# A change to a kernel

A Trainium2 kernel in raw Bass. Each change is traced through the code before it is run; then its result is given, and at the end why.

## The inputs

From the reference program:

~~~python
kernel_name = 'mk_dlrm_tower_d1_rec_r8_c8d416'
~~~

The reference program's inputs, by name, type and shape:

~~~text
dense_ctx: float32 [512, 16]
ids: int32 [512, 39]
tbl_0: float32 [1000, 16]
tbl_1: float32 [1250, 16]
tbl_2: float32 [125000, 16]
tbl_3: float32 [1250, 16]
tbl_4: float32 [1000, 16]
tbl_5: float32 [1250, 16]
tbl_6: float32 [1250, 16]
tbl_7: float32 [125000, 16]
tbl_8: float32 [1250, 16]
tbl_9: float32 [125000, 16]
tbl_10: float32 [125000, 16]
tbl_11: float32 [125000, 16]
tbl_12: float32 [12500, 16]
tbl_13: float32 [1000, 16]
tbl_14: float32 [125000, 16]
tbl_15: float32 [125000, 16]
tbl_16: float32 [12500, 16]
tbl_17: float32 [1000, 16]
tbl_18: float32 [1250, 16]
tbl_19: float32 [125000, 16]
tbl_20: float32 [1250, 16]
tbl_21: float32 [125000, 16]
tbl_22: float32 [12500, 16]
tbl_23: float32 [1250, 16]
tbl_24: float32 [12500, 16]
tbl_25: float32 [125000, 16]
tbl_26: float32 [1000, 16]
tbl_27: float32 [1000, 16]
tbl_28: float32 [1250, 16]
tbl_29: float32 [1000, 16]
tbl_30: float32 [1250, 16]
tbl_31: float32 [12500, 16]
tbl_32: float32 [1000, 16]
tbl_33: float32 [1250, 16]
tbl_34: float32 [1000, 16]
tbl_35: float32 [125000, 16]
tbl_36: float32 [1000, 16]
tbl_37: float32 [1000, 16]
tbl_38: float32 [125000, 16]
W_top1: float32 [400, 512]
b_top1: float32 [512]
W_top2: float32 [512, 256]
b_top2: float32 [256]
W_top3: float32 [256, 1]
L0_rec_W0: float32 [128, 1521]
L0_rec_b0: float32 [128]
L0_rec_W1: float32 [128, 4992]
L0_rec_b1: float32 [128]
L0_rec_W2: float32 [128, 4992]
L0_rec_b2: float32 [128]
~~~

## The kernel

This version passes the check below. Parts that the changes do not touch are left out, as marked.

~~~python
from contextlib import ExitStack
import concourse.bass as bass
from concourse import mybir
ALU = mybir.AluOpType
ACT = mybir.ActivationFunctionType
AX_X = mybir.AxisListType.X
AX_XY = mybir.AxisListType.XY
F32 = mybir.dt.float32
F32R = mybir.dt.float32r
I32 = mybir.dt.int32
P = 128
B = 512
F = 39
D = 16
H = 128
TB = P // D
TILES = B // TB
QT = 4
QB = QT * TB
QN = QT * P
QUADS = TILES // QT
SHIFTS = (F + 1) // 2
SPC = 3
CHUNKS = -(-SHIFTS // SPC)
REP = SPC * F
XROWS = REP + CHUNKS - 1
FPG = P // QB
GATHERS = -(-F // FPG)
DG = 4
DI = D // DG
SIZES = [4, 4, 4, 4, 4, 4, 4, 4, 3, 4]
FIRST = [sum(SIZES[:g]) for g in range(len(SIZES))]
GROUPS = len(SIZES)
YBANKS = 5
KIND = "AADAADAADA"
DVE_GROUPS = [g for g in range(GROUPS) if KIND[g] == "D"]
ACT_GROUPS = [g for g in range(GROUPS) if KIND[g] == "A"]
DVE_STEPS = sum(SIZES[g] for g in DVE_GROUPS)
DVE_DONE = {g: sum(SIZES[x] for x in DVE_GROUPS if x <= g) for g in DVE_GROUPS}
ACT_STEPS = len(ACT_GROUPS)
SLOT = [4, 0, 6, 2, 8, 11, 13]
ADDED = [(0, 1), (2, 3)]
EARLY = slice(4, 10)
EARLY_FIRST = slice(0, 10)
LATE = [slice(10, 16), slice(11, 17)]
ACCS = [10, 16]
BIASED = 15
PAIRS = 17
REDUCTIONS = 2
MULTIPLIED_IN = {(0, 0): [2], (0, 1): [3], (1, 0): [4], (1, 1): [5], (2, 0): [6]}
MULTIPLIED_AHEAD = {(3, 1): [0, 1]}
GATHERED_IN = {(0, 1): range(0, 2), (1, 1): range(2, 4), (2, 1): range(4, 8), (3, 0): range(8, 9),
               (3, 1): range(9, GATHERS)}
REPEATED_IN = (1, 1)
TURNED_AFTER, KEPT_AFTER = (2, 4), (2, 6)
THIRD_TURNED_AFTER, THIRD_KEPT_AFTER = (2, 9), (3, 0)
SUMMED_AFTER = {(0, 2): 0, (0, 5): 1, (0, 8): 2, (1, 1): 3, (1, 8): 4, (2, 8): 5, (3, 2): 6}
SECOND_SUMMED_AFTER = {(1, 9): 0, (2, 1): 1, (2, 3): 2, (2, 5): 3, (2, 7): 4, (3, 0): 5, (3, 2): 6}
FIRST_SUMMED_AFTER = {2: [0], 3: [1], 4: [2], 5: [3], 6: [4], 7: [5, 6]}
SECOND_REGROUPED_AFTER, SECOND_TURNED_AFTER, SECOND_KEPT_AFTER = 3, 7, 7
SUM_D_AFTER = 6
MLP_AFTER = {(0, 3): (0, 0), (1, 3): (1, 0), (2, 3): (0, 1), (3, 3): (1, 1)}
TURNS = ([("w2", g) for g in range(GROUPS)] + [("w1", g) for g in range(4)] + [("w0", 0), ("w0", 1)]
         + [("w1", g) for g in range(4, GROUPS)] + [("dense", 0)])
SPLIT_TURNS = [n for n, (what, g) in enumerate(TURNS) if what == "w1"]
W0_PARTS = 3
W2_PARTS = GROUPS // 2
SYM = F + CHUNKS - 1
def wait(engine, semaphore, value):
    if value > 0:
        engine.wait_ge(semaphore, value)
def gather_rows(g):
    return QB * min(FPG, F - FPG * g)
def laid_through(q):
    return 16 * FPG * DG * (q - 1)
def chunk_rows(c):
    return F * sum(c + CHUNKS * a < SHIFTS for a in range(SPC))
def build(nc, dense_ctx, ids, bases, table, W_top1, b_top1, W_top2, b_top2, W_top3, W0, b0, W1, b1, W2, b2, out):
    K1 = W_top1.shape[0]
    M1 = W_top1.shape[1]
    M2 = W_top2.shape[1]
    C = dense_ctx.shape[1]
    MC1, MC2 = M1 // P, M2 // P
    w2t_dram = nc.dram_tensor("w2t_dram", (P, F * H), F32, kind="Internal").ap()
    with ExitStack() as ctx:
        def sb(name, shape, dt=F32):
            return ctx.enter_context(nc.sbuf_tensor(name, shape, dt))
        def sem(name):
            return ctx.enter_context(nc.semaphore(name))
        ps_y = ctx.enter_context(nc.psum_tensor("ps_y", [P, YBANKS, 512], F32))
        ps_x1 = ctx.enter_context(nc.psum_tensor("ps_x1", [P, 512], F32))
        ps_tr = ctx.enter_context(nc.psum_tensor("ps_tr", [P, 512], F32))
        ps_g = ctx.enter_context(nc.psum_tensor("ps_g", [P, 512], F32))
        ps_h1 = [ps_tr[:], ps_x1[:], ps_y[:, 0, :], ps_y[:, 1, :]]
        ps_r3 = ps_y[:, 2, :]
        ps_h2 = [ps_y[:, 3, :], ps_y[:, 4, :]]
        ps_out = ps_g[0:1, :]
        w1_hi = sb("w1_hi", [P, F * H], F32R)
        w1_lo = sb("w1_lo", [P, F * H], F32R)
        w0t = sb("w0t", [P, CHUNKS, H])
        g_all = sb("g_all", [P, F + 1, B])
        room = sb("room", [P, (CHUNKS + 3) * QN])
        bz = room[:, 0:CHUNKS * QN].rearrange("p (c n) -> p c n", n=QN)
        xa = room[:, CHUNKS * QN:(CHUNKS + 1) * QN]
        x0 = room[:, (CHUNKS + 1) * QN:(CHUNKS + 3) * QN].rearrange("p (a n) -> p a n", n=QN)
        w2t = room[:, 0:F * H]
        ids_all = sb("ids_all", [P, QUADS * GATHERS], I32)
        base = sb("base", [P, GATHERS], I32)
        index = sb("index", [P, 2, GATHERS], I32)
# ... lines 110 to 112 left out
        ident = sb("ident", [P, P])
        mask = sb("mask", [P, TB])
        x1_hi = sb("x1_hi", [P, 2, QN], F32R)
        x1_lo = sb("x1_lo", [P, 2, QN], F32R)
        xt = sb("xt", [P, 2, QT, F])
        bd = sb("bd", [P, 2, QT, F + 1, TB])
        prod = sb("prod", [P, PAIRS, H, 2])
        x2 = sb("x2", [P, 2, H])
        r1 = sb("r1", [P, B])
        dense_t = sb("dense_t", [C, B])
        wt2 = sb("wt2", [P, MC1, M2])
# ... lines 124 to 126 left out
        b02_sum = columns[:, 2:4]
        bt1 = columns[:, 4:4 + MC1]
        bt2 = columns[:, 4 + MC1:4 + MC1 + MC2]
        wt3 = columns[:, 4 + MC1 + MC2:]
        r3 = w0t[:].rearrange("p c h -> p (c h)")[:, 0:B]
        flat_prod = prod[:].rearrange("p n h l -> p (n h l)")
        y_row = flat_prod[:, 0:B]
        w0_sym = flat_prod[:, 0:CHUNKS * REP]
        wt1 = emb_room[:].rearrange("p (c m) -> p c m", m=M1)
        flat_g = g_all[:].rearrange("p j b -> p (j b)")
        w1_in = flat_g[:, 0:F * H]
        w2_in = flat_g[:, F * H:2 * F * H]
        w2_out = flat_g[:, 2 * F * H:3 * F * H]
        w0_in = flat_g[:, 3 * F * H + B:3 * F * H + B + F * F]
        dense_at = 3 * F * H + B + F * F
        dense_in = flat_g[:, dense_at:dense_at + B // P * C].rearrange("p (c d) -> p c d", d=C)
# ... lines 143 to 145 left out
        h1 = g_all
        h2 = g_all[:, MC1:MC1 + MC2, :]
# ... lines 148 to 150 left out
        w1_ld = [sem(f"w1_ld_{g}") for g in range(GROUPS)]
        w2_ld = [sem(f"w2_ld_{n}") for n in range(W2_PARTS)]
# ... lines 153 to 164 left out
        prep_tr, prep_act, prep_dve = sem("prep_tr"), sem("prep_act"), sem("prep_dve")
        w2_saved = sem("w2_saved")
        laid_out = sem("laid_out")
        emb_made = sem("emb_made")
        emb_turned, x0_made = sem("emb_turned"), sem("x0_made")
# ... lines 170 to 173 left out
        z_made, z_used = sem("z_made"), sem("z_used")
        x1_hi_made, x1_lo_made = sem("x1_hi_made"), sem("x1_lo_made")
        xt_turned, xt_made, bd_made = sem("xt_turned"), sem("xt_made"), sem("bd_made")
        y_made = sem("y_made")
        dve_step, act_step, pool_step = sem("dve_step"), sem("act_step"), sem("pool_step")
        reduced = sem("reduced")
        g_summed, g_kept = sem("g_summed"), sem("g_kept")
        late_w2, late_mlp = sem("late_w2"), sem("late_mlp")
        r1_made = sem("r1_made")
        r1_done, r3_summed, r3_made = sem("r1_done"), sem("r3_summed"), sem("r3_made")
        h1_summed, h1_made = sem("h1_summed"), sem("h1_made")
        h2_summed, h2_made = sem("h2_summed"), sem("h2_made")
        y_summed, y_out, stored = sem("y_summed"), sem("y_out"), sem("stored")
        block = ctx.enter_context(nc.Block())
        def share_rest(queue, a):
            at = -CHUNKS * a % F
            queue.dma_start(xa[F * a:F * (a + 1), P:], x0[at:at + F, 0, P:]).then_inc(first_shared, 16)
        def cut_rest(queue, c):
            n = chunk_rows(c)
            queue.dma_start(bz[0:n, c, P:], x0[c:c + n, 0, P:]).then_inc(first_window[c], 16)
# ... lines 194 to 200 left out
        def _(sp):
            def lay_out(q):
                wait(sp, gathered[q % 2], 16 * GATHERS * (q // 2 + 1))
                wait(sp, emb_turned, q)
                for f in range(FPG):
                    n = len(range(f, F, FPG))
                    src = rows[QB * f:QB * (f + 1), q % 2, 0:n, :]
                    for e in range(DG):
                        sp.dma_start(packed[QB * e:QB * (e + 1), f:F:FPG, :],
                                     src[:, :, DI * e:DI * (e + 1)]).then_inc(laid_out, 16)
            def share_rows(q, landed):
                wait(sp, z_made, CHUNKS * q)
                for a in range(SPC):
                    at = -CHUNKS * a % F
                    sp.dma_start(xa[F * a:F * (a + 1), :], x0[at:at + F, q % 2, :]).then_inc(landed, 16)
            def cut_window(q, c, landed):
                wait(sp, z_used, CHUNKS * (q - 1) + c + 1)
                n = chunk_rows(c)
                sp.dma_start(bz[0:n, c, :], x0[c:c + n, q % 2, :]).then_inc(landed, 16)
            sp.dma_start(ids_all[:], ids).then_inc(ids_ld, 16)
            sp.dma_start(dense_in, dense_ctx.rearrange("(c p) d -> p c d", p=P)).then_inc(dense_ld, 16)
            for dst, src in ((b0_col[:], b0), (b2_col[:], b2)):
                sp.dma_start(dst, src.rearrange("(c p) -> p c", p=P),
                             allow_slow_non_contiguous=True).then_inc(small_ld, 16)
            sp.dma_start(b1_row[:], b1.rearrange("(a h) -> a h", a=1).broadcast_to([P, H])).then_inc(small_ld, 16)
            for n in range(W2_PARTS):
                cols = slice(FIRST[2 * n] * H, (FIRST[2 * n + 1] + SIZES[2 * n + 1]) * H)
                sp.dma_start(w2_in[:, cols], W2[:, cols]).then_inc(w2_ld[n], 16)
            for g in range(GROUPS):
                cols = slice(FIRST[g] * H, (FIRST[g] + SIZES[g]) * H)
                sp.dma_start(w1_in[:, cols], W1[:, cols]).then_inc(w1_ld[g], 16)
            sp.wait_ge(x0_made, 1)
            for a in range(SPC):
                share_rest(sp, a)
            for c in range(1, CHUNKS, 2):
                cut_rest(sp, c)
            sp.wait_ge(prep_act, len(TURNS))
            sp.dma_start(w2t_dram, w2_out).then_inc(w2_saved, 16)
            for q in range(1, QUADS):
                sp.wait_ge(x0_made, q + 1)
                share_rows(q, shared[q % 2])
                for c in range(1, CHUNKS):
                    cut_window(q, c, cut[q % 2])
                if q + 1 < QUADS:
                    lay_out(q + 1)
                if q == 2:
                    for dst, src in ((bt1[:], b_top1), (bt2[:], b_top2)):
                        sp.dma_start(dst, src.rearrange("(c p) -> p c", p=P),
                                     allow_slow_non_contiguous=True).then_inc(late_mlp, 16)
                    sp.dma_start(wt3[:], W_top3.rearrange("(c p) a -> p (c a)", p=P),
                                 allow_slow_non_contiguous=True).then_inc(late_mlp, 16)
            sp.wait_ge(emb_turned, QUADS)
            sp.dma_start(wt1[:, 0:K1 // P, :],
                         W_top1[0:K1 // P * P, :].rearrange("(c p) m -> p c m", p=P)).then_inc(late_mlp, 16)
            sp.dma_start(wt1[0:C, K1 // P, :], W_top1[K1 // P * P:K1, :]).then_inc(late_mlp, 16)
            sp.dma_start(wt2[:], W_top2.rearrange("(c p) m -> p c m", p=P)).then_inc(late_mlp, 16)
            sp.wait_ge(w2_saved, 16)
            sp.wait_ge(z_used, CHUNKS * QUADS)
            sp.wait_ge(xt_turned, QUADS)
            sp.dma_start(w2t, w2t_dram).then_inc(late_w2, 16)
            sp.wait_ge(y_out, 1)
            sp.dma_start(out.rearrange("b a -> a b"), y_row[0:1, :]).then_inc(stored, 16)
            sp.wait_ge(stored, 16)
        @block.gpsimd
        def _(pool):
            def make_index(q):
                wait(pool, laid_out, laid_through(q - 2) if q > 3 else 0)
                if q == 2:
                    pool.wait_ge(regrouped_dve, 1)
                    pool.wait_ge(regrouped_act, 1)
                if q == 3:
                    pool.wait_ge(regrouped_pool, 1)
                    pool.wait_ge(regrouped_act, 2)
                nc.gpsimd.tensor_tensor(index[:, q % 2, :], ids_all[:, q * GATHERS:(q + 1) * GATHERS], base[:],
                                        ALU.add).then_inc(index_made, 1)
                wait(pool, index_made, q + 1)
# ... lines 277 to 353 left out
        def _(act):
# ... lines 355 to 359 left out
            def keep_x0(q):
                wait(act, z_made, CHUNKS * (q - 1))
                wait(act, emb_turned, q + 1)
                dst = x0[0:XROWS, q % 2, :].rearrange("p (t d b) -> p d t b", d=D, b=TB)
                src = ps_tr[0:XROWS].rearrange("p (d t b) -> p d t b", d=D, b=TB)
                nc.scalar.copy(dst, src).then_inc(x0_made, 1)
# ... lines 366 to 370 left out
            def keep_x1(q):
                wait(act, y_made, GROUPS * QT * (q - 1))
                wait(act, z_used, CHUNKS * (q + 1))
                nc.scalar.activation(x1_hi[:, q % 2, :], ps_x1[:], ACT.Identity,
                                     bias=b0_col[:, 0:1]).then_inc(x1_hi_made, 1)
            def keep_turn(n):
                act.wait_ge(prep_tr, n + 1)
                bank = ps_y[:, n % YBANKS, :]
                what, g = TURNS[n]
                if what in ("w1", "w2"):
                    cols = slice(FIRST[g] * H, (FIRST[g] + SIZES[g]) * H)
                    dst, src = (w1_hi if what == "w1" else w2_out)[:, cols], bank[:, 0:SIZES[g] * H]
                elif what == "w0":
                    c = 4 * g
                    full = [x for x in range(c, min(c + 4, CHUNKS)) if chunk_rows(x) == REP]
# ... lines 386 to 421 left out
            def scale(T, g):
                k = ACT_GROUPS.index(g)
                q, ti = T // QT, T % QT
                wait(act, reduced, REDUCTIONS * (T - 1) + (1 if k < 5 else 2))
                wait(act, y_made, GROUPS * T + g + 1)
                for m in range(SIZES[g]):
                    ins = nc.scalar.activation(prod[:, SLOT[k] + m // 2, :, m % 2], ps_y[:, g % YBANKS, m * H:(m + 1) * H],
                                               ACT.Copy, scale=xt[:, q % 2, ti, FIRST[g] + m:FIRST[g] + m + 1])
                ins.then_inc(act_step, 1)
            def keep_g(T):
                if T == 0:
                    act.wait_ge(w2_saved, 16)
                wait(act, g_summed, T + 1)
                src = ps_g[:, 0:(F + 1) * TB].rearrange("p (j b) -> p j b", b=TB)
                nc.scalar.copy(g_all[:, :, T * TB:(T + 1) * TB], src).then_inc(g_kept, 1)
            for T in range(TILES):
                q, ti = T // QT, T % QT
                if ti == 0:
                    act.wait_ge(xt_made, q + 1)
                for g in ACT_GROUPS:
                    scale(T, g)
# ... lines 443 to 456 left out
                        keep_x0(q + 2)
                    if g == 7 and T > 0:
                        keep_g(T - 1)
            keep_g(TILES - 1)
            act.wait_ge(bsum_made, 1)
            act.wait_ge(r3_summed, 1)
            nc.scalar.activation(r3, ps_r3, ACT.Identity, bias=b02_sum[:, 1:2]).then_inc(r3_made, 1)
            for m in range(MC1):
                act.wait_ge(h1_summed, m + 1)
                nc.scalar.activation(h1[:, m, :], ps_h1[m], ACT.Relu, bias=bt1[:, m:m + 1]).then_inc(h1_made, 1)
            for m in range(MC2):
                act.wait_ge(h2_summed, m + 1)
                nc.scalar.activation(h2[:, m, :], ps_h2[m], ACT.Relu, bias=bt2[:, m:m + 1]).then_inc(h2_made, 1)
            act.wait_ge(y_summed, 1)
            nc.scalar.copy(y_row[0:1, :], ps_out).then_inc(y_out, 1)
        @block.vector
        def _(dve):
            dve.wait_ge(ident_made, 1)
# ... lines 475 to 497 left out
            def sym_rows(at, chunks, n):
                src = sym[:, at:at + 1]
                return bass.AP(src.tensor, src.offset, [list(src.ap[0]), [F, chunks], [F + 1, n]])
# ... lines 501 to 506 left out
            def spread(q):
                wait(dve, g_summed, QT * (q - 1))
                wait(dve, xt_made, q + 1)
                src = ps_tr[:, 0:QT * (F + 1)].rearrange("p (t j) -> p t j", t=QT)[:, :, 0:F]
                nc.vector.tensor_tensor(bd[:, q % 2, :, 0:F, :],
                                        src[:, :, :, None].broadcast_to([P, QT, F, TB]),
                                        mask[:, None, None, :].broadcast_to([P, QT, F, TB]),
                                        ALU.mult).then_inc(bd_made, 1)
# ... lines 515 to 519 left out
            def sum_x1(q):
                nc.vector.tensor_reduce(r1[:, QB * q:QB * (q + 1)].rearrange("p (t b) -> p t b", b=TB),
                                        ps_x1[:].rearrange("p (t d b) -> p t b d", d=D, b=TB), AX_X,
                                        ALU.add).then_inc(r1_made, 1)
            for n in SPLIT_TURNS:
                what, g = TURNS[n]
                dve.wait_ge(prep_act, n + 1)
                cols = slice(FIRST[g] * H, (FIRST[g] + SIZES[g]) * H)
                nc.vector.tensor_tensor(w1_lo[:, cols], ps_y[:, n % YBANKS, 0:SIZES[g] * H], w1_hi[:, cols],
                                        ALU.subtract).then_inc(prep_dve, 1)
            dve.wait_ge(gathered[0], 16 * GATHERS)
            for f in range(FPG // 2):
# ... lines 532 to 565 left out
            def scale_and_sum(T, g):
                q, ti = T // QT, T % QT
                dve.wait_ge(y_made, GROUPS * T + g + 1)
                for m in range(SIZES[g]):
                    done = DVE_DONE[g] - SIZES[g] + m
                    a = prod[:, ACCS[T % 2], :, done % 2]
                    y = ps_y[:, g % YBANKS, m * H:(m + 1) * H]
                    x = xt[:, q % 2, ti, FIRST[g] + m:FIRST[g] + m + 1]
                    wait(dve, dve_step, DVE_STEPS * T + done - 1)
                    if done < 2:
                        ins = nc.vector.tensor_scalar(a, y, x, None, ALU.mult)
                    else:
                        ins = nc.vector.scalar_tensor_tensor(out=a, in0=y, scalar=x, in1=a, op0=ALU.mult, op1=ALU.add)
                    ins.then_inc(dve_step, 1)
# ... lines 580 to 585 left out
            def reduce_late(T):
                dve.wait_ge(act_step, ACT_STEPS * (T + 1))
                dve.wait_ge(dve_step, DVE_STEPS * (T + 1))
                dve.wait_ge(reduced, REDUCTIONS * T + 1)
                wait(dve, g_summed, T - 1)
                nc.vector.tensor_reduce(x2[:, T % 2, :], prod[:, LATE[T % 2]].rearrange("p n h l -> p h n l"), AX_XY,
                                        ALU.add).then_inc(reduced, 1)
# ... lines 593 to 595 left out
            for T in range(TILES):
# ... lines 597 to 617 left out
                scale_and_sum(T, DVE_GROUPS[2])
                if ti == 1 and q + 1 < QUADS:
                    spread(q + 1)
                if T == TILES - QT:
                    dve.wait_ge(bsum_made, 1)
                    dve.wait_ge(r1_made, QUADS)
                    nc.vector.tensor_scalar(r1[:], r1[:], b02_sum[:, 0:1], None, ALU.add).then_inc(r1_done, 1)
            reduce_late(TILES - 1)
        @block.tensor
        def _(pe):
            def turn_rows(q):
                pe.wait_ge(emb_made, q + 1)
                wait(pe, bd_made, q)
                for d in range(DI):
                    ins = nc.tensor.transpose(ps_tr[0:XROWS, d * P:(d + 1) * P], packed[:, :, d], ident[:])
                ins.then_inc(emb_turned, 1)
            def turn_x(q):
                pe.wait_ge(x0_made, q + 1)
                for t in range(QT):
                    ins = nc.tensor.transpose(ps_tr[:, t * (F + 1):t * (F + 1) + F],
                                              x0[0:F, q % 2, t * P:(t + 1) * P], ident[0:F, 0:F])
                ins.then_inc(xt_turned, 1)
            def layer0(q, c):
                r = chunk_rows(c)
                if c == 0:
                    wait(pe, x1_lo_made, q)
                    wait(pe, r1_made, q)
                pe.wait_ge(z_made, CHUNKS * q + c + 1)
                nc.tensor.matmul(ps_x1[:], w0t[0:r, c, :], bz[0:r, c, :], start=c == 0,
                                 stop=c == CHUNKS - 1).then_inc(z_used, 1)
            def turn_prep(n):
                if n >= YBANKS:
                    pe.wait_ge(prep_act, n - YBANKS + 1)
                    if n - YBANKS in SPLIT_TURNS:
                        pe.wait_ge(prep_dve, SPLIT_TURNS.index(n - YBANKS) + 1)
                bank = ps_y[:, n % YBANKS, :]
                what, g = TURNS[n]
                if what in ("w1", "w2"):
                    pe.wait_ge(w1_ld[g] if what == "w1" else w2_ld[g // 2], 16)
                if what in ("w1", "w2"):
                    src = w1_in if what == "w1" else w2_in
                    for m in range(SIZES[g]):
                        j = FIRST[g] + m
                        ins = nc.tensor.transpose(bank[:, m * H:(m + 1) * H], src[:, j * H:(j + 1) * H], ident[:])
                elif what == "w0":
                    pe.wait_ge(w0_summed, 1)
                    for c in range(4 * g, min(4 * g + 4, CHUNKS)):
# ... lines 665 to 702 left out
            def layer1(T, g):
                h, ti = T // QT % 2, T % QT
                n = slice(ti * P, (ti + 1) * P)
                before, t = (g - YBANKS, T) if g >= YBANKS else (g + YBANKS, T - 1)
                if KIND[before] == "D":
                    wait(pe, dve_step, DVE_STEPS * t + DVE_DONE[before])
                else:
                    wait(pe, act_step, ACT_STEPS * t + ACT_GROUPS.index(before) + 1)
                cols = slice(FIRST[g] * H, (FIRST[g] + SIZES[g]) * H)
                y = ps_y[:, g % YBANKS, 0:SIZES[g] * H]
                hi, lo = x1_hi[:, h, n], x1_lo[:, h, n]
                nc.tensor.matmul(y, hi, w1_hi[:, cols], start=True, stop=False)
                nc.tensor.matmul(y, hi, w1_lo[:, cols], start=False, stop=False)
                nc.tensor.matmul(y, lo, w1_hi[:, cols], start=False, stop=True).then_inc(y_made, 1)
            def known_mlp1(m, part):
                if (m, part) == (0, 0):
                    pe.wait_ge(late_mlp, 16 * 6)
                    pe.wait_ge(bd_made, QUADS)
                    pe.wait_ge(x1_lo_made, QUADS)
                    pe.wait_ge(r1_made, QUADS)
                if (m, part) == (0, 1):
                    pe.wait_ge(r1_done, 1)
                w, z = (wt1[0:C, 3, m * P:(m + 1) * P], dense_t[:]) if part == 0 else (wt1[:, 0, m * P:(m + 1) * P], r1[:])
                nc.tensor.matmul(ps_h1[m], w, z, start=part == 0, stop=False)
            def sum_d(T):
                pe.wait_ge(reduced, REDUCTIONS * (T + 1))
                pe.wait_ge(bd_made, T // QT + 1)
                wait(pe, g_kept, T)
                nc.tensor.matmul(ps_g[:, 0:(F + 1) * TB], x2[:, T % 2, :],
                                 bd[:, T // QT % 2, T % QT].rearrange("p j b -> p (j b)"),
                                 start=True, stop=True).then_inc(g_summed, 1)
            for T in range(TILES):
# ... lines 735 to 738 left out
                elif T == 1 or ti == 0:
                    pe.wait_ge(x1_lo_made, q + 1)
                for g in range(GROUPS):
                    layer1(T, g)
                    if nxt and (ti, g) == (1, 4):
                        turn_x(q + 1)
                    if g == SUM_D_AFTER and T > 0:
                        sum_d(T - 1)
                    if T == 0:
                        for c in FIRST_SUMMED_AFTER.get(g, ()):
# ... lines 749 to 753 left out
                    order = SUMMED_AFTER if q > 0 else SECOND_SUMMED_AFTER
                    if nxt and (ti, g) in order:
                        layer0(q + 1, order[ti, g])
                    if not nxt and (ti, g) in MLP_AFTER:
                        known_mlp1(*MLP_AFTER[ti, g])
            for m in range(2, MC1):
                if m == 2:
                    pe.wait_ge(dve_step, DVE_STEPS * (TILES - 1) + DVE_DONE[YBANKS])
                else:
                    pe.wait_ge(act_step, ACT_STEPS * (TILES - 1) + ACT_GROUPS.index(YBANKS + 1) + 1)
                for part in range(2):
                    known_mlp1(m, part)
            sum_d(TILES - 1)
            pe.wait_ge(late_w2, 16)
            pe.wait_ge(g_kept, TILES)
            pe.wait_ge(act_step, ACT_STEPS * TILES)
            for j in range(F):
                ins = nc.tensor.matmul(ps_r3, w2t[:, j * H:(j + 1) * H], g_all[:, j, :], start=j == 0, stop=j == F - 1)
            ins.then_inc(r3_summed, 1)
            for m in range(MC1):
                nc.tensor.matmul(ps_h1[m], wt1[:, 1, m * P:(m + 1) * P], g_all[:, F, :], start=False, stop=False)
            pe.wait_ge(r3_made, 1)
            for m in range(MC1):
                nc.tensor.matmul(ps_h1[m], wt1[:, 2, m * P:(m + 1) * P], r3, start=False,
                                 stop=True).then_inc(h1_summed, 1)
            for half in (range(MC1 - 1), range(MC1 - 1, MC1)):
                for m in range(MC2):
                    for c in half:
                        if m == 0:
                            pe.wait_ge(h1_made, c + 1)
                        ins = nc.tensor.matmul(ps_h2[m], wt2[:, c, m * P:(m + 1) * P], h1[:, c, :],
                                               start=c == 0, stop=c == MC1 - 1)
                    if MC1 - 1 in half:
                        ins.then_inc(h2_summed, 1)
            for m in range(MC2):
                pe.wait_ge(h2_made, m + 1)
                ins = nc.tensor.matmul(ps_out, wt3[:, m:m + 1], h2[:, m, :], start=m == 0, stop=m == MC2 - 1)
            ins.then_inc(y_summed, 1)
_TABLES = [f"tbl_{f}" for f in range(F)]
_REST = ["W_top1", "b_top1", "W_top2", "b_top2", "W_top3", "L0_rec_W0", "L0_rec_b0", "L0_rec_W1", "L0_rec_b1",
         "L0_rec_W2", "L0_rec_b2"]
def kernel(**inputs):
# ... lines 796 to 811 left out
    for name, a in laid_out.items():
        a = _np.ascontiguousarray(a)
        arrays[f"in_{name}"] = a
        aps[name] = nc.dram_tensor(f"in_{name}", a.shape, _mybir.dt.from_np(a.dtype), kind="ExternalInput").ap()
    out = nc.dram_tensor("out_y", (B, 1), F32, kind="ExternalOutput").ap()
# ... lines 817 to 820 left out
~~~

## The check

Each version is built for the chip and then run in the instruction-level simulator with its race detector on. The run must end, and the outputs must be finite and agree with the reference within bounds. A version can fail by a data race, a semaphore race, a deadlock, NaN or inf, wrong values, a read of memory that it has not written, or a refusal by the build. The simulator fills memory that was never written with NaN and refuses most reads of bytes that still belong to an earlier tile.

## Change 1, to the kernel above

~~~diff
--- before.py
+++ after.py
@@ -60,11 +60,22 @@
 SECOND_REGROUPED_AFTER, SECOND_TURNED_AFTER, SECOND_KEPT_AFTER = 3, 7, 7
 SUM_D_AFTER = 6
 MLP_AFTER = {(0, 3): (0, 0), (1, 3): (1, 0), (2, 3): (0, 1), (3, 3): (1, 1)}
-TURNS = ([("w2", g) for g in range(GROUPS)] + [("w1", g) for g in range(4)] + [("w0", 0), ("w0", 1)]
-         + [("w1", g) for g in range(4, GROUPS)] + [("dense", 0)])
+TURNS = ([("w1", g) for g in range(4)] + [("w0", 0), ("w0", 1)] + [("w1", g) for g in range(4, GROUPS)]
+         + [("dense", 0)])
+PREP_BANKS = YBANKS + 2
 SPLIT_TURNS = [n for n, (what, g) in enumerate(TURNS) if what == "w1"]
 W0_PARTS = 3
-W2_PARTS = GROUPS // 2
+W2_SIZE = 4
+W2_GROUPS = -(-F // W2_SIZE)
+W2_PARTS = W2_GROUPS // 2
+W2_TURNED_IN = {QT * (n // 2 + 1 + n % 2) + (0 if n % 2 else 3): n for n in range(W2_GROUPS)}
+W2_TURNED_AFTER = 4
+W2_SAVED_BEHIND = 4
+HALF = B // 2
+PAIR = 2
+STEPS = -(-F // PAIR)
+RING = 4
+H1_AFTER, H2_AFTER, OUT_AFTER = STEPS + 3, STEPS + 8, STEPS + 13
 SYM = F + CHUNKS - 1
 def wait(engine, semaphore, value):
     if value > 0:
@@ -81,7 +92,8 @@
     M2 = W_top2.shape[1]
     C = dense_ctx.shape[1]
     MC1, MC2 = M1 // P, M2 // P
-    w2t_dram = nc.dram_tensor("w2t_dram", (P, F * H), F32, kind="Internal").ap()
+    w2_dram = [nc.dram_tensor(f"w2_{what}_dram", (P, W2_GROUPS * W2_SIZE * H), F32, kind="Internal").ap()
+               for what in ("hi", "lo")]
     with ExitStack() as ctx:
         def sb(name, shape, dt=F32):
             return ctx.enter_context(nc.sbuf_tensor(name, shape, dt))
@@ -92,9 +104,11 @@
         ps_tr = ctx.enter_context(nc.psum_tensor("ps_tr", [P, 512], F32))
         ps_g = ctx.enter_context(nc.psum_tensor("ps_g", [P, 512], F32))
         ps_h1 = [ps_tr[:], ps_x1[:], ps_y[:, 0, :], ps_y[:, 1, :]]
-        ps_r3 = ps_y[:, 2, :]
-        ps_h2 = [ps_y[:, 3, :], ps_y[:, 4, :]]
+        ps_r3 = [ps_y[:, 2, 0:HALF], ps_y[:, 4, 0:HALF]]
+        ps_h2 = [[ps_y[:, 3, 0:HALF], ps_y[:, 3, HALF:]], [ps_y[:, 2, 0:HALF], ps_y[:, 3, 0:HALF]]]
         ps_out = ps_g[0:1, :]
+        def prep_bank(n):
+            return (ps_y[:, n % PREP_BANKS, :] if n % PREP_BANKS < YBANKS else (ps_x1, ps_g)[n % PREP_BANKS - YBANKS])
         w1_hi = sb("w1_hi", [P, F * H], F32R)
         w1_lo = sb("w1_lo", [P, F * H], F32R)
         w0t = sb("w0t", [P, CHUNKS, H])
@@ -103,7 +117,7 @@
         bz = room[:, 0:CHUNKS * QN].rearrange("p (c n) -> p c n", n=QN)
         xa = room[:, CHUNKS * QN:(CHUNKS + 1) * QN]
         x0 = room[:, (CHUNKS + 1) * QN:(CHUNKS + 3) * QN].rearrange("p (a n) -> p a n", n=QN)
-        w2t = room[:, 0:F * H]
+        w2_hi, w2_lo = w1_hi, w1_lo
         ids_all = sb("ids_all", [P, QUADS * GATHERS], I32)
         base = sb("base", [P, GATHERS], I32)
         index = sb("index", [P, 2, GATHERS], I32)
@@ -114,6 +128,8 @@
         mask = sb("mask", [P, TB])
         x1_hi = sb("x1_hi", [P, 2, QN], F32R)
         x1_lo = sb("x1_lo", [P, 2, QN], F32R)
+        g_hi = sb("g_hi", [P, RING, PAIR * HALF], F32R)
+        g_lo = [x[:, par, :] for par in range(2) for x in (x1_hi, x1_lo)]
         xt = sb("xt", [P, 2, QT, F])
         bd = sb("bd", [P, 2, QT, F + 1, TB])
         prod = sb("prod", [P, PAIRS, H, 2])
@@ -135,8 +151,10 @@
         wt1 = emb_room[:].rearrange("p (c m) -> p c m", m=M1)
         flat_g = g_all[:].rearrange("p j b -> p (j b)")
         w1_in = flat_g[:, 0:F * H]
-        w2_in = flat_g[:, F * H:2 * F * H]
-        w2_out = flat_g[:, 2 * F * H:3 * F * H]
+        w2_rows = W2_SIZE * H // HALF
+        def w2_home(low, g, n=1):
+            at = (0 if low else W2_GROUPS * w2_rows) + w2_rows * g
+            return g_all[:, at:at + w2_rows * n, HALF:]
         w0_in = flat_g[:, 3 * F * H + B:3 * F * H + B + F * F]
         dense_at = 3 * F * H + B + F * F
         dense_in = flat_g[:, dense_at:dense_at + B // P * C].rearrange("p (c d) -> p c d", d=C)
@@ -178,9 +196,12 @@
         dve_step, act_step, pool_step = sem("dve_step"), sem("act_step"), sem("pool_step")
         reduced = sem("reduced")
         g_summed, g_kept = sem("g_summed"), sem("g_kept")
-        late_w2, late_mlp = sem("late_w2"), sem("late_mlp")
+        w2_turned, w2_hi_made, w2_lo_made = sem("w2_turned"), sem("w2_hi_made"), sem("w2_lo_made")
+        late_mlp = sem("late_mlp")
+        late_w2 = [sem(f"late_w2_{n}") for n in range(GROUPS // 2)]
+        g_hi_made, g_lo_made, g_used = sem("g_hi_made"), sem("g_lo_made"), sem("g_used")
         r1_made = sem("r1_made")
-        r1_done, r3_summed, r3_made = sem("r1_done"), sem("r3_summed"), sem("r3_made")
+        r1_done, r3_made = sem("r1_done"), sem("r3_made")
         h1_summed, h1_made = sem("h1_summed"), sem("h1_made")
         h2_summed, h2_made = sem("h2_summed"), sem("h2_made")
         y_summed, y_out, stored = sem("y_summed"), sem("y_out"), sem("stored")
@@ -223,9 +244,6 @@
                 sp.dma_start(dst, src.rearrange("(c p) -> p c", p=P),
                              allow_slow_non_contiguous=True).then_inc(small_ld, 16)
             sp.dma_start(b1_row[:], b1.rearrange("(a h) -> a h", a=1).broadcast_to([P, H])).then_inc(small_ld, 16)
-            for n in range(W2_PARTS):
-                cols = slice(FIRST[2 * n] * H, (FIRST[2 * n + 1] + SIZES[2 * n + 1]) * H)
-                sp.dma_start(w2_in[:, cols], W2[:, cols]).then_inc(w2_ld[n], 16)
             for g in range(GROUPS):
                 cols = slice(FIRST[g] * H, (FIRST[g] + SIZES[g]) * H)
                 sp.dma_start(w1_in[:, cols], W1[:, cols]).then_inc(w1_ld[g], 16)
@@ -234,8 +252,22 @@
                 share_rest(sp, a)
             for c in range(1, CHUNKS, 2):
                 cut_rest(sp, c)
-            sp.wait_ge(prep_act, len(TURNS))
-            sp.dma_start(w2t_dram, w2_out).then_inc(w2_saved, 16)
+            def load_w2(n):
+                cols = 2 * W2_SIZE * H
+                have = min(F * H - cols * n, cols)
+                full = have // HALF
+                dst = w2_home(True, 2 * n, 2)
+                sp.dma_start(dst[:, 0:full, :],
+                             W2[:, cols * n:cols * n + full * HALF].rearrange("p (r c) -> p r c", c=HALF)).then_inc(w2_ld[n], 16)
+                if have > full * HALF:
+                    sp.dma_start(dst[:, full, 0:have - full * HALF],
+                                 W2[:, cols * n + full * HALF:cols * n + have]).then_inc(w2_ld[n], 16)
+            def save_w2(n):
+                sp.wait_ge(w2_lo_made, 2 * n + 2)
+                cols = slice(2 * W2_SIZE * H * n, 2 * W2_SIZE * H * (n + 1))
+                for low in range(2):
+                    sp.dma_start(w2_dram[low][:, cols].rearrange("p (r c) -> p r c", c=HALF),
+                                 w2_home(low, 2 * n, 2)).then_inc(w2_saved, 16)
             for q in range(1, QUADS):
                 sp.wait_ge(x0_made, q + 1)
                 share_rows(q, shared[q % 2])
@@ -243,6 +275,12 @@
                     cut_window(q, c, cut[q % 2])
                 if q + 1 < QUADS:
                     lay_out(q + 1)
+                if q <= W2_PARTS:
+                    if q == 1:
+                        sp.wait_ge(prep_tr, len(TURNS))
+                    load_w2(q - 1)
+                if 0 <= q - W2_SAVED_BEHIND < W2_PARTS:
+                    save_w2(q - W2_SAVED_BEHIND)
                 if q == 2:
                     for dst, src in ((bt1[:], b_top1), (bt2[:], b_top2)):
                         sp.dma_start(dst, src.rearrange("(c p) -> p c", p=P),
@@ -254,13 +292,17 @@
                          W_top1[0:K1 // P * P, :].rearrange("(c p) m -> p c m", p=P)).then_inc(late_mlp, 16)
             sp.dma_start(wt1[0:C, K1 // P, :], W_top1[K1 // P * P:K1, :]).then_inc(late_mlp, 16)
             sp.dma_start(wt2[:], W_top2.rearrange("(c p) m -> p c m", p=P)).then_inc(late_mlp, 16)
-            sp.wait_ge(w2_saved, 16)
-            sp.wait_ge(z_used, CHUNKS * QUADS)
-            sp.wait_ge(xt_turned, QUADS)
-            sp.dma_start(w2t, w2t_dram).then_inc(late_w2, 16)
-            sp.wait_ge(y_out, 1)
-            sp.dma_start(out.rearrange("b a -> a b"), y_row[0:1, :]).then_inc(stored, 16)
-            sp.wait_ge(stored, 16)
+            sp.wait_ge(w2_saved, 32 * W2_PARTS)
+            for n in range(GROUPS // 2):
+                sp.wait_ge(y_made, GROUPS * (TILES - 1) + 2 * n + 2)
+                cols = slice(FIRST[2 * n] * H, (FIRST[2 * n + 1] + SIZES[2 * n + 1]) * H)
+                for low, dst in enumerate((w2_hi, w2_lo)):
+                    sp.dma_start(dst[:, cols].bitcast(F32), w2_dram[low][:, cols]).then_inc(late_w2[n], 16)
+            for half in range(2):
+                n = slice(HALF * half, HALF * (half + 1))
+                sp.wait_ge(y_out, half + 1)
+                sp.dma_start(out.rearrange("b a -> a b")[:, n], y_row[0:1, n]).then_inc(stored, 16)
+            sp.wait_ge(stored, 32)
         @block.gpsimd
         def _(pool):
             def make_index(q):
@@ -375,11 +417,11 @@
                                      bias=b0_col[:, 0:1]).then_inc(x1_hi_made, 1)
             def keep_turn(n):
                 act.wait_ge(prep_tr, n + 1)
-                bank = ps_y[:, n % YBANKS, :]
+                bank = prep_bank(n)
                 what, g = TURNS[n]
-                if what in ("w1", "w2"):
+                if what == "w1":
                     cols = slice(FIRST[g] * H, (FIRST[g] + SIZES[g]) * H)
-                    dst, src = (w1_hi if what == "w1" else w2_out)[:, cols], bank[:, 0:SIZES[g] * H]
+                    dst, src = w1_hi[:, cols], bank[:, 0:SIZES[g] * H]
                 elif what == "w0":
                     c = 4 * g
                     full = [x for x in range(c, min(c + 4, CHUNKS)) if chunk_rows(x) == REP]
@@ -429,8 +471,8 @@
                                                ACT.Copy, scale=xt[:, q % 2, ti, FIRST[g] + m:FIRST[g] + m + 1])
                 ins.then_inc(act_step, 1)
             def keep_g(T):
-                if T == 0:
-                    act.wait_ge(w2_saved, 16)
+                if T == TILES // 2:
+                    act.wait_ge(w2_saved, 32 * W2_PARTS)
                 wait(act, g_summed, T + 1)
                 src = ps_g[:, 0:(F + 1) * TB].rearrange("p (j b) -> p j b", b=TB)
                 nc.scalar.copy(g_all[:, :, T * TB:(T + 1) * TB], src).then_inc(g_kept, 1)
@@ -457,18 +499,52 @@
                         keep_x0(q + 2)
                     if g == 7 and T > 0:
                         keep_g(T - 1)
-            keep_g(TILES - 1)
+                    if g == 6 and T in W2_TURNED_IN:
+                        n = W2_TURNED_IN[T]
+                        act.wait_ge(w2_turned, n + 1)
+                        nc.scalar.copy(w2_home(False, n).bitcast(F32R),
+                                       ps_tr[:].rearrange("p (r c) -> p r c", c=HALF)).then_inc(w2_hi_made, 1)
+            def high_part(u):
+                half, first = u // STEPS, u % STEPS * PAIR
+                n = min(PAIR, F - first)
+                wait(act, g_used, u - RING + 1)
+                nc.scalar.copy(g_hi[:, u % RING, 0:n * HALF].rearrange("p (j b) -> p j b", b=HALF),
+                               g_all[:, first:first + n, HALF * half:HALF * (half + 1)]).then_inc(g_hi_made, 1)
+            def keep_r3(half):
+                n = slice(HALF * half, HALF * (half + 1))
+                act.wait_ge(g_used, STEPS * (half + 1))
+                nc.scalar.activation(r3[:, n], ps_r3[half], ACT.Identity, bias=b02_sum[:, 1:2]).then_inc(r3_made, 1)
+            def keep_h1(half):
+                n = slice(HALF * half, HALF * (half + 1))
+                for m in range(MC1):
+                    act.wait_ge(h1_summed, MC1 * half + m + 1)
+                    nc.scalar.activation(h1[:, m, n], ps_h1[m][:, n], ACT.Relu, bias=bt1[:, m:m + 1]).then_inc(h1_made, 1)
+            def keep_h2(half):
+                n = slice(HALF * half, HALF * (half + 1))
+                for m in range(MC2):
+                    act.wait_ge(h2_summed, MC2 * half + m + 1)
+                    nc.scalar.activation(h2[:, m, n], ps_h2[half][m], ACT.Relu, bias=bt2[:, m:m + 1]).then_inc(h2_made, 1)
+            def keep_y(half):
+                n = slice(HALF * half, HALF * (half + 1))
+                act.wait_ge(y_summed, half + 1)
+                nc.scalar.copy(y_row[0:1, n], ps_out[:, n]).then_inc(y_out, 1)
             act.wait_ge(bsum_made, 1)
-            act.wait_ge(r3_summed, 1)
-            nc.scalar.activation(r3, ps_r3, ACT.Identity, bias=b02_sum[:, 1:2]).then_inc(r3_made, 1)
-            for m in range(MC1):
-                act.wait_ge(h1_summed, m + 1)
-                nc.scalar.activation(h1[:, m, :], ps_h1[m], ACT.Relu, bias=bt1[:, m:m + 1]).then_inc(h1_made, 1)
-            for m in range(MC2):
-                act.wait_ge(h2_summed, m + 1)
-                nc.scalar.activation(h2[:, m, :], ps_h2[m], ACT.Relu, bias=bt2[:, m:m + 1]).then_inc(h2_made, 1)
-            act.wait_ge(y_summed, 1)
-            nc.scalar.copy(y_row[0:1, :], ps_out).then_inc(y_out, 1)
+            for u in range(2 * STEPS):
+                if u == RING:
+                    keep_g(TILES - 1)
+                if u == H1_AFTER + 1:
+                    keep_r3(0)
+                high_part(u)
+                if u == H1_AFTER + RING:
+                    keep_h1(0)
+                if u == H2_AFTER + RING:
+                    keep_h2(0)
+                if u == OUT_AFTER + RING:
+                    keep_y(0)
+            keep_r3(1)
+            keep_h1(1)
+            keep_h2(1)
+            keep_y(1)
         @block.vector
         def _(dve):
             dve.wait_ge(ident_made, 1)
@@ -525,7 +601,7 @@
                 what, g = TURNS[n]
                 dve.wait_ge(prep_act, n + 1)
                 cols = slice(FIRST[g] * H, (FIRST[g] + SIZES[g]) * H)
-                nc.vector.tensor_tensor(w1_lo[:, cols], ps_y[:, n % YBANKS, 0:SIZES[g] * H], w1_hi[:, cols],
+                nc.vector.tensor_tensor(w1_lo[:, cols], prep_bank(n)[:, 0:SIZES[g] * H], w1_hi[:, cols],
                                         ALU.subtract).then_inc(prep_dve, 1)
             dve.wait_ge(gathered[0], 16 * GATHERS)
             for f in range(FPG // 2):
@@ -618,11 +694,27 @@
                 scale_and_sum(T, DVE_GROUPS[2])
                 if ti == 1 and q + 1 < QUADS:
                     spread(q + 1)
+                if T in W2_TURNED_IN:
+                    n = W2_TURNED_IN[T]
+                    dve.wait_ge(w2_hi_made, n + 1)
+                    nc.vector.tensor_tensor(w2_home(True, n).bitcast(F32R),
+                                            ps_tr[:].rearrange("p (r c) -> p r c", c=HALF),
+                                            w2_home(False, n), ALU.subtract).then_inc(w2_lo_made, 1)
                 if T == TILES - QT:
                     dve.wait_ge(bsum_made, 1)
                     dve.wait_ge(r1_made, QUADS)
                     nc.vector.tensor_scalar(r1[:], r1[:], b02_sum[:, 0:1], None, ALU.add).then_inc(r1_done, 1)
             reduce_late(TILES - 1)
+            for u in range(2 * STEPS):
+                half, first = u // STEPS, u % STEPS * PAIR
+                n = min(PAIR, F - first)
+                if u < RING:
+                    dve.wait_ge(y_made, GROUPS * (TILES - (QT if u < 2 else 0)))
+                dve.wait_ge(g_hi_made, u + 1)
+                nc.vector.tensor_tensor(g_lo[u % RING][:, 0:n * HALF].rearrange("p (j b) -> p j b", b=HALF),
+                                        g_all[:, first:first + n, HALF * half:HALF * (half + 1)],
+                                        g_hi[:, u % RING, 0:n * HALF].bitcast(F32).rearrange("p (j b) -> p j b", b=HALF),
+                                        ALU.subtract).then_inc(g_lo_made, 1)
         @block.tensor
         def _(pe):
             def turn_rows(q):
@@ -633,10 +725,22 @@
                 ins.then_inc(emb_turned, 1)
             def turn_x(q):
                 pe.wait_ge(x0_made, q + 1)
+                wait(pe, w2_lo_made, sum(T <= QT * (q - 1) for T in W2_TURNED_IN))
                 for t in range(QT):
                     ins = nc.tensor.transpose(ps_tr[:, t * (F + 1):t * (F + 1) + F],
                                               x0[0:F, q % 2, t * P:(t + 1) * P], ident[0:F, 0:F])
                 ins.then_inc(xt_turned, 1)
+            def turn_w2(T):
+                n = W2_TURNED_IN[T]
+                if n % 2 == 0:
+                    pe.wait_ge(w2_ld[n // 2], 16 if n // 2 < W2_PARTS - 1 else 32)
+                pe.wait_ge(x0_made, T // QT + 3 if n % 2 == 0 else T // QT + 2)
+                wait(pe, w2_lo_made, n)
+                src = w2_home(True, n)
+                for m in range(min(W2_SIZE, F - W2_SIZE * n)):
+                    ins = nc.tensor.transpose(ps_tr[:, m * H:(m + 1) * H],
+                                              src[:, m // 2, m % 2 * H:(m % 2 + 1) * H], ident[:])
+                ins.then_inc(w2_turned, 1)
             def layer0(q, c):
                 r = chunk_rows(c)
                 if c == 0:
@@ -646,19 +750,17 @@
                 nc.tensor.matmul(ps_x1[:], w0t[0:r, c, :], bz[0:r, c, :], start=c == 0,
                                  stop=c == CHUNKS - 1).then_inc(z_used, 1)
             def turn_prep(n):
-                if n >= YBANKS:
-                    pe.wait_ge(prep_act, n - YBANKS + 1)
-                    if n - YBANKS in SPLIT_TURNS:
-                        pe.wait_ge(prep_dve, SPLIT_TURNS.index(n - YBANKS) + 1)
-                bank = ps_y[:, n % YBANKS, :]
+                if n >= PREP_BANKS:
+                    pe.wait_ge(prep_act, n - PREP_BANKS + 1)
+                    if n - PREP_BANKS in SPLIT_TURNS:
+                        pe.wait_ge(prep_dve, SPLIT_TURNS.index(n - PREP_BANKS) + 1)
+                bank = prep_bank(n)
                 what, g = TURNS[n]
-                if what in ("w1", "w2"):
-                    pe.wait_ge(w1_ld[g] if what == "w1" else w2_ld[g // 2], 16)
-                if what in ("w1", "w2"):
-                    src = w1_in if what == "w1" else w2_in
+                if what == "w1":
+                    pe.wait_ge(w1_ld[g], 16)
                     for m in range(SIZES[g]):
                         j = FIRST[g] + m
-                        ins = nc.tensor.transpose(bank[:, m * H:(m + 1) * H], src[:, j * H:(j + 1) * H], ident[:])
+                        ins = nc.tensor.transpose(bank[:, m * H:(m + 1) * H], w1_in[:, j * H:(j + 1) * H], ident[:])
                 elif what == "w0":
                     pe.wait_ge(w0_summed, 1)
                     for c in range(4 * g, min(4 * g + 4, CHUNKS)):
@@ -742,6 +844,8 @@
                     layer1(T, g)
                     if nxt and (ti, g) == (1, 4):
                         turn_x(q + 1)
+                    if T in W2_TURNED_IN and g == W2_TURNED_AFTER:
+                        turn_w2(T)
                     if g == SUM_D_AFTER and T > 0:
                         sum_d(T - 1)
                     if T == 0:
@@ -764,31 +868,61 @@
                 for part in range(2):
                     known_mlp1(m, part)
             sum_d(TILES - 1)
-            pe.wait_ge(late_w2, 16)
+            def r2_part(half):
+                n = slice(HALF * half, HALF * (half + 1))
+                for m in range(MC1):
+                    nc.tensor.matmul(ps_h1[m][:, n], wt1[:, 1, m * P:(m + 1) * P], g_all[:, F, n], start=False, stop=False)
+            def r3_part(half):
+                n = slice(HALF * half, HALF * (half + 1))
+                pe.wait_ge(r3_made, half + 1)
+                for m in range(MC1):
+                    nc.tensor.matmul(ps_h1[m][:, n], wt1[:, 2, m * P:(m + 1) * P], r3[:, n], start=False,
+                                     stop=True).then_inc(h1_summed, 1)
+            def mlp2_product(half, c, m):
+                n = slice(HALF * half, HALF * (half + 1))
+                return nc.tensor.matmul(ps_h2[half][m], wt2[:, c, m * P:(m + 1) * P], h1[:, c, n],
+                                        start=c == 0, stop=c == MC1 - 1)
+            def mlp3(half):
+                n = slice(HALF * half, HALF * (half + 1))
+                for m in range(MC2):
+                    pe.wait_ge(h2_made, MC2 * half + m + 1)
+                    ins = nc.tensor.matmul(ps_out[:, n], wt3[:, m:m + 1], h2[:, m, n], start=m == 0, stop=m == MC2 - 1)
+                ins.then_inc(y_summed, 1)
+            for u in range(2 * STEPS):
+                half, first = u // STEPS, u % STEPS * PAIR
+                pe.wait_ge(g_lo_made, u + 1)
+                for j in range(first, min(first + PAIR, F)):
+                    if half == 0:
+                        part = next(n for n in range(GROUPS // 2) if j < FIRST[2 * n + 1] + SIZES[2 * n + 1])
+                        pe.wait_ge(late_w2[part], 32)
+                    hi = g_hi[:, u % RING, (j - first) * HALF:(j - first + 1) * HALF]
+                    lo = g_lo[u % RING][:, (j - first) * HALF:(j - first + 1) * HALF]
+                    w_hi, w_lo = w2_hi[:, j * H:(j + 1) * H], w2_lo[:, j * H:(j + 1) * H]
+                    nc.tensor.matmul(ps_r3[half], w_hi, hi, start=j == 0, stop=False)
+                    nc.tensor.matmul(ps_r3[half], w_lo, hi, start=False, stop=False)
+                    ins = nc.tensor.matmul(ps_r3[half], w_hi, lo, start=False, stop=j == F - 1)
+                ins.then_inc(g_used, 1)
+                if u == H1_AFTER:
+                    r2_part(0)
+                    r3_part(0)
+                if u == H2_AFTER:
+                    pe.wait_ge(h1_made, MC1)
+                    for m in range(MC2):
+                        for c in range(MC1):
+                            ins = mlp2_product(0, c, m)
+                        ins.then_inc(h2_summed, 1)
+                if u == OUT_AFTER:
+                    mlp3(0)
             pe.wait_ge(g_kept, TILES)
-            pe.wait_ge(act_step, ACT_STEPS * TILES)
-            for j in range(F):
-                ins = nc.tensor.matmul(ps_r3, w2t[:, j * H:(j + 1) * H], g_all[:, j, :], start=j == 0, stop=j == F - 1)
-            ins.then_inc(r3_summed, 1)
-            for m in range(MC1):
-                nc.tensor.matmul(ps_h1[m], wt1[:, 1, m * P:(m + 1) * P], g_all[:, F, :], start=False, stop=False)
-            pe.wait_ge(r3_made, 1)
-            for m in range(MC1):
-                nc.tensor.matmul(ps_h1[m], wt1[:, 2, m * P:(m + 1) * P], r3, start=False,
-                                 stop=True).then_inc(h1_summed, 1)
-            for half in (range(MC1 - 1), range(MC1 - 1, MC1)):
+            r2_part(1)
+            r3_part(1)
+            for c in range(MC1):
+                pe.wait_ge(h1_made, MC1 + c + 1)
                 for m in range(MC2):
-                    for c in half:
-                        if m == 0:
-                            pe.wait_ge(h1_made, c + 1)
-                        ins = nc.tensor.matmul(ps_h2[m], wt2[:, c, m * P:(m + 1) * P], h1[:, c, :],
-                                               start=c == 0, stop=c == MC1 - 1)
-                    if MC1 - 1 in half:
+                    ins = mlp2_product(1, c, m)
+                    if c == MC1 - 1:
                         ins.then_inc(h2_summed, 1)
-            for m in range(MC2):
-                pe.wait_ge(h2_made, m + 1)
-                ins = nc.tensor.matmul(ps_out, wt3[:, m:m + 1], h2[:, m, :], start=m == 0, stop=m == MC2 - 1)
-            ins.then_inc(y_summed, 1)
+            mlp3(1)
 _TABLES = [f"tbl_{f}" for f in range(F)]
 _REST = ["W_top1", "b_top1", "W_top2", "b_top2", "W_top3", "L0_rec_W0", "L0_rec_b0", "L0_rec_W1", "L0_rec_b1",
          "L0_rec_W2", "L0_rec_b2"]
~~~

### Trace

1. Hunks in order.
- Constants: `TURNS` drops the w2 turns (13 remain); `PREP_BANKS` = 7, `W2_GROUPS` = 10, `W2_PARTS` = 5, `HALF` = 256, `STEPS` = 20, `RING` = 4, `H1_AFTER, H2_AFTER, OUT_AFTER` = 23, 28, 33.
- DRAM: two `w2_dram` of [128, 5120].
- PSUM: `ps_r3`, `ps_h2` per half; `prep_bank` adds `ps_x1`, `ps_g`.
- SBUF: `w2_hi, w2_lo` alias `w1_hi, w1_lo`; new `g_hi`; `g_lo` aliases `x1_hi`, `x1_lo`; `w2_home` lies in `g_all[:, :, HALF:]`.
- New semaphores `w2_turned`, `w2_hi_made`, `w2_lo_made`, `late_w2[n]`, `g_hi_made`, `g_lo_made`, `g_used`.
- SP: `load_w2`, `save_w2`, reload into `w2_hi/lo`, two output stores.
- ACT: `keep_turn` bank, `keep_g` wait, W2 high copy from `ps_tr`, new tail.
- DVE: split bank, W2 low subtract, `g_lo` loop.
- PE: `turn_x` wait, `turn_w2`, `turn_prep` banks, new tail.

2. Schedule. `W2_TURNED_IN` maps n=0→T 7, 1→8, 2→11, 3→12, up to 8→23, 9→24. `w2_rows` = 2; low homes are rows 0..19, high homes rows 20..39. `load_w2(4)`: have = 4992 − 4096 = 896, full = 3, remainder 128, so two DMAs; `turn_w2` waits 32 for that part, which matches.

3. Does `load_w2` overwrite live staging data? It lands in rows 0..19, columns 256 on; `w1_in` covers rows 0..9. `sp.wait_ge(prep_tr, len(TURNS))` precedes the first load, so the transposes reading `w1_in` are complete. `w0_in` starts at 15488, row 30, and `dense_in` follows. The ACT high copies reach those rows only from n=5 at T=16, long after ACT has kept every prep turn.

4. `ps_tr` in `turn_w2`. At T=7 (q=1, ti=3, g=4) PE waits `x0_made` ≥ 4, so `keep_x0(3)` has read the rows turned at (2, 4). At T=8 it waits `x0_made` ≥ 4 and `w2_lo_made` ≥ 1. `turn_x(3)` at T=9 waits on the count of turns with T ≤ 8, which is 2; at q=7 the count for T ≤ 24 is 10. The next `turn_rows` waits `bd_made`, and `spread` follows the subtract on DVE. The calls of `keep_x0` and `turn_rows` are partly left out. The printed waits order each printed user of the bank.

5. Last group, n=9 at T=24. `range(min(W2_SIZE, F - W2_SIZE * n))` gives 3 transposes, columns 0..383. ACT and DVE read all of `ps_tr[:]`. Columns 384..511 were written by the fourth transpose of n=8 at T=23, under the same tensor name, so they are written and finite. DVE overwrites the unloaded piece of row 19 before `save_w2(4)` reads it. The reload takes columns up to 4992 only, so the stale piece never reaches a matmul.

6. Saving. `save_w2(q − 4)` for q = 4..8 waits `w2_lo_made` ≥ 2n+2. For n=0 that comes at T=8, for n=4 at T=24, while SP is serving quad 8; the turn does not depend on later SP work, so no cycle forms. Only the total 160 of `w2_saved` is waited on. `keep_g(32)` is the first write to columns 256 on and waits for it. The reload waits `y_made` ≥ 630 + 2n + 2, the last reads of those `w1` columns, and PE waits `late_w2[part]` ≥ 32.

7. Space. `g_hi` adds 4·512·4 = 8192 bytes a partition. Lines 110 to 112, 124 to 126 and 143 to 145 are left out, so the total cannot be formed.

8. Ring. `high_part(u)` waits `g_used` ≥ u − 3; DVE waits `g_hi_made` ≥ u + 1, so its write to `g_lo[u % RING]` follows PE's use at u − 4. Slots 0 and 1 are parity 0, last read in quad 14, hence `y_made` ≥ 600; slots 2 and 3 are parity 1, hence 640. Tail waits: `keep_r3(0)` sits before `high_part(24)`, and PE at u=23 needs only that. `keep_h1(0)` follows `high_part(27)`, which needs `g_used` ≥ 24; PE at u=28 waits `h1_made` ≥ 4. `keep_h2(0)` after u=32 and `mlp3(0)` at u=33 fit likewise. No deadlock arises in the tail.

9. Removed waits. `pe.wait_ge(act_step, ACT_STEPS * TILES)` is gone; `high_part(0)` follows the last `scale` on ACT and PE waits `g_lo_made` ≥ 1 before writing bank 2. The Trainium skill, "PSUM — Partial Sum Buffer", has the ScalarE queue as strict FIFO. `mlp3(0)` writes `ps_g` at u=33, after `keep_g(63)` at u=4 through the same chain. `keep_h1(0)` overwrites `g_all[:, 0:4, 0:256]`, whose reads ended before `h1_summed`.

10. `ps_h1` banks. `known_mlp1` opens each with `start=part == 0` over the whole bank; the halves add disjoint columns without start, so the bits stay set. ACT reads half 0 before `high_part(28)`, and PE writes half 1 only after u=39. The `stop=True` of half 0 precedes further `start=False` matmuls in the bank; the same skill page says the last flag has no effect on the bits.

11. `ps_h2[0]`: are two groups in one bank safe? `ps_y[:, 3, 0:HALF]` and `ps_y[:, 3, HALF:]` are both bank 3. The bits are safe: the loop runs m outside, c inside, so group 0 is finished before group 1 starts, and a start clears bits, not data. The access order is another matter. PE issues
`ins = mlp2_product(0, c, m)` for m=0, then `ins.then_inc(h2_summed, 1)`, then the four matmuls of m=1 with no wait between. ACT in `keep_h2(0)` runs `act.wait_ge(h2_summed, MC2 * half + m + 1)`, which is 1 for m=0, and reads `ps_h2[0][0]`.

12. Does any earlier ACT wait cover the m=1 matmuls? `keep_h2(0)` runs at u = 32, after `high_part(32)`, which waits `g_used` ≥ 29. PE increments `g_used` at u to u + 1, so 29 comes from the `ps_r3` matmuls of u=28, and `ins.then_inc(g_used, 1)` stands before `if u == H2_AFTER`. That value therefore predates both `ps_h2` groups; 30 would have been needed. The only bound on the m=0 read is `h2_summed` ≥ 1. ACT reads bank 3, columns 0..255, all 128 partitions, while PE writes bank 3, columns 256..511, with nothing ordering them. ACT is likely parked on that very wait when it fires. The Trainium skill, "PSUM — Partial Sum Buffer", states that a TensorE write and a ScalarE read in one bank and quadrant collide even at disjoint columns. The passing code kept its two `ps_h2` in banks 3 and 4.

13. Remaining places. `ps_h2[1]` uses banks 2 and 3, so c outside, m inside keeps the two groups apart; their earlier readers precede `keep_h1(1)` on ACT. `keep_y(0)` reads `ps_g` before `keep_h2(1)`, which `mlp3(1)` waits on. The F32R writes by ACT and DVE mirror `x1_hi`; for the DMA into `dst[:, cols].bitcast(F32)` and DVE's F32 read of rows written as F32R, the Trainium skill does not say whether the build objects. `ps_x1` and `ps_g` as prep banks are handed on in lines partly left out.

14. Weighing. Possible and earlier: a build refusal over space or F32R views, or an unordered prep-bank handover, none shown by the printed lines. Shown on every schedule: the unordered ACT read and PE write in bank 3 at `H2_AFTER`. The forecast is a PSUM bank conflict in `keep_h2(0)` against `mlp2_product(0, c, 1)`.

Verdict before the run: it fails with a data race (chance of passing: 22 in 100).

### Result

The version failed with a data race.

~~~text
PsumBankConflict: PSUM bank conflict (core 0): Activation READ(ps_y) and the earlier PE WRITE(ps_y) both use PSUM bank 3, partitions 0-31, and nothing orders them: the earlier instruction is PE instruction #2522 and engine Activation is only synchronized with PE instructions through #2518.
Prior Instruction I-10940 :  PE Matmult out=[dt.float32@ps_y_set+1792:[[2560, 128], [1, 256]]] in=[dt.float32@g_all_set+1536:[[20480, 128], [1, 256]], dt.float32@wt2_set+896:[[1024, 128], [1, 128]]] start_tensor_calc=False stop_tensor_calc=True tile_size=(128, 128) tile_position=(0, 0)  update:S[h2_summed]++1
Current Instruction I-4734 : ACT Activation wait:S[h2_summed]>=1 out=[dt.float32@g_all_set+2048:[[20480, 128], [1, 256]]] in=[dt.float32@ps_y_set+1536:[[2560, 128], [1, 256]], dt.float32@columns_set+8:[[12, 128], [1, 1]], 1, 0] func=ActivationFunctionType.Relu  update:S[h2_made]++1
~~~

## Trying a fix

Steps 11 and 12 found this. PE #2522, at offset 1792, is c=3, m=1; Activation reads offset 1536, also bank 3, covered only through #2518, the last m=0 product. The pair needs two banks; bank 2 is free once `r3_made` is 1, which `r3_part(0)` awaits.

~~~diff
--- before.py
+++ after.py
@@ -106,5 +106,5 @@
         ps_h1 = [ps_tr[:], ps_x1[:], ps_y[:, 0, :], ps_y[:, 1, :]]
         ps_r3 = [ps_y[:, 2, 0:HALF], ps_y[:, 4, 0:HALF]]
-        ps_h2 = [[ps_y[:, 3, 0:HALF], ps_y[:, 3, HALF:]], [ps_y[:, 2, 0:HALF], ps_y[:, 3, 0:HALF]]]
+        ps_h2 = [[ps_y[:, 2, 0:HALF], ps_y[:, 3, 0:HALF]], [ps_y[:, 2, 0:HALF], ps_y[:, 3, 0:HALF]]]
         ps_out = ps_g[0:1, :]
         def prep_bank(n):
~~~

The m=1 products now write bank 3 while `keep_h2(0)` reads bank 2. Bank 4 still holds `ps_r3[1]`. Both halves reuse the same columns, but `mlp3(0)` waits `h2_made` ≥ 2 before any half 1 product. No wait, count or allocation changes. The remaining risk is a later fault the stopped run never reached, in `keep_y`, the half 1 tail or the values; the printed waits order those, so a pass is likely. Chance of passing: 88 in 100.

The patched version stopped with an error in the simulator.

~~~text
RuntimeError: I-11020: start=False matmul into ps_tr outside an open accumulation group in that PSUM bank (none started, already stopped, or the data belongs to another group): missing start=True?
~~~

### A second try, on top of the first

The run shows the bank 3 fault gone; a second one that it hid now shows. `ps_tr` is `ps_h1[0]`. `known_mlp1` opens one group over all 512 columns, `r3_part(0)` closes it with `stop=True`, and `r2_part(1)` then adds with `start=False`, so I-11020 is most likely its m=0 product. All four `ps_h1` banks have this slip. Step 10 judged the bits on the chip, where the last flag has no effect, but the simulator counts the group as stopped. Each half needs its own group. Leaving the group open would make `keep_h1(0)` read it unfinished, which no printed line shows the check accepts. So the known products are split by half too, those of half 1 opening a new group in `r2_part(1)`.

~~~diff
--- before.py
+++ after.py
@@ -817,5 +817,6 @@
                 nc.tensor.matmul(y, hi, w1_lo[:, cols], start=False, stop=False)
                 nc.tensor.matmul(y, lo, w1_hi[:, cols], start=False, stop=True).then_inc(y_made, 1)
-            def known_mlp1(m, part):
+            def known_mlp1(m, part, half=0):
+                n = slice(HALF * half, HALF * (half + 1))
                 if (m, part) == (0, 0):
                     pe.wait_ge(late_mlp, 16 * 6)
@@ -825,6 +826,7 @@
                 if (m, part) == (0, 1):
                     pe.wait_ge(r1_done, 1)
-                w, z = (wt1[0:C, 3, m * P:(m + 1) * P], dense_t[:]) if part == 0 else (wt1[:, 0, m * P:(m + 1) * P], r1[:])
-                nc.tensor.matmul(ps_h1[m], w, z, start=part == 0, stop=False)
+                w, z = ((wt1[0:C, 3, m * P:(m + 1) * P], dense_t[:, n]) if part == 0
+                        else (wt1[:, 0, m * P:(m + 1) * P], r1[:, n]))
+                nc.tensor.matmul(ps_h1[m][:, n], w, z, start=part == 0, stop=False)
             def sum_d(T):
                 pe.wait_ge(reduced, REDUCTIONS * (T + 1))
@@ -872,4 +874,7 @@
                 n = slice(HALF * half, HALF * (half + 1))
                 for m in range(MC1):
+                    if half == 1:
+                        for part in range(2):
+                            known_mlp1(m, part, half)
                     nc.tensor.matmul(ps_h1[m][:, n], wt1[:, 1, m * P:(m + 1) * P], g_all[:, F, n], start=False, stop=False)
             def r3_part(half):
~~~

Every half now runs start, adds and stop in its own columns. The start of half 1 clears bits of half 0, whose sums ACT has read, since PE waited `h1_made` ≥ 4 at u=28. `wt1`, `dense_t` and `r1` have no later printed writer, and the repeated waits are already met. Eight more matmuls are issued than in the plain split, none on a new buffer. The half 1 tail and the final values remain unproven, yet a pass is likely. Chance of passing: 86 in 100.

The patched version passed the check.

The patched version passed, though it was not run on a chip. It cures the bank 3 overlap, and each half of `ps_h1` gets its own group. Given up: half 1's known products for m = 0 and 1 leave the last quad, and those for m = 2 and 3 move from just after the last tile to `r2_part(1)`. "The pair needs two banks" is too strong: holding the m=0 read until `h2_summed` ≥ 2 also orders it. A `stop` set only in half 1 was not tried, so "Each half needs its own group" was not shown.

## Why change 1 failed

The Trainium skill, "PSUM — Partial Sum Buffer", keeps two engines apart per bank and quadrant, even at disjoint columns. Before the change the same per-m wait was enough, because `ps_h2` lay in banks 3 and 4. On a chip, overlapping accesses raise a collision error and the reader mostly gets wrong data.

The second fault falls under the check's rule as the message puts it: here the `start=False` matmul must belong to an open group in its bank, and `stop=True` closed that group. Before the change one full-width `stop=True` came last in each `ps_h1` bank. By that page the last flag has no observable effect on a chip, so there the half 1 sums would still add. The second patch therefore satisfies the check's rule and mends nothing that a chip would get wrong; the first patch removes the fault that a chip would meet.

The trace in hindsight. Steps 11 and 12 decided the first fault and hold.

Step 10 reasoned from the chip's bits alone. The check also keeps account of open groups and refused the `start=False` matmul that followed half 0's `stop=True`. That fault showed only once the bank 3 conflict was gone.

Step 4 rested on left-out calls of `keep_x0` and `turn_rows`, and step 13 on the left-out handover of the prep banks. "ACT is likely parked on that very wait" was a guess that the finding did not need.

The runs show that the build accepted the space and the F32R views. The patched version ran to the end, with no fault reported in the left-out handovers.

To carry over. When a change packs two matmul outputs into column halves of one PSUM bank, check every TensorE write to that bank in the quadrants read, not only those of the group being read: each must be covered by the reader's wait or must itself wait for the read. When it splits an accumulation by columns, check also that each `start=False` matmul finds a group open in its bank, not yet closed by a `stop`, as the message asks.
